# A change to a kernel

A Trainium2 kernel in raw Bass. Each change is traced through the code before it is run; then its result is given, and at the end why.

## The inputs

From the reference program:

~~~python
kernel_name = 'mk_adj_preln_d2_adj_512_3db684'
~~~

The reference program's inputs, by name, type and shape:

~~~text
x: float32 [4096, 512]
adj: float32 [4096, 4096]
L0_gnn_W: float32 [8, 512, 64]
L0_gnn_a_origin: float32 [8, 64]
L0_gnn_a_dst: float32 [8, 64]
L1_gnn_Wks: float32 [8, 512, 64]
L1_gnn_Wqs: float32 [8, 512, 64]
L1_gnn_Wvs: float32 [8, 512, 64]
L1_gnn_Wo: float32 [8, 64, 512]
~~~

## The kernel

This version passes the check below. Parts that the changes do not touch are left out, as marked.

~~~python
import concourse.bass as bass
from concourse import mybir
from contextlib import ExitStack
F32 = mybir.dt.float32
BF16 = mybir.dt.bfloat16
FP16 = mybir.dt.float16
FP8 = mybir.dt.float8e4
U8 = mybir.dt.uint8
U16 = mybir.dt.uint16
ALU = mybir.AluOpType
ACT = mybir.ActivationFunctionType
AX = mybir.AxisListType
RMAX = bass.bass_isa.ReduceOp.max
P = 128
N = 4096
D = 512
H = 8
HD = D // H
NT = N // P
FC = D // P
PAIRS = H // 2
BLK = 512
NB = N // BLK
TB = BLK // P
CH = 4
KC = NT // CH
CW = N // CH
EPS = 1e-5
HEADROOM0 = 60.0
NARROW = 9.0
MX_TOP = 32768.0
E_TOP = 16384.0
HEADROOM1 = 60.0
W_TOP = 64.0
EDGE = 2.0
EDGE_BYTE = 64
AB = 3
HALVES = 2
SB = 3
PB = 4
OB = 2
OWN = (5, 9, 11, 15, 17, 19, 25, 29, 31)
SHARED = [k for k in range(N // P) if k not in OWN]
BLOCKED = -2.0 ** 120
KB = 1024
def graph_layers(nc, x, adj, w0, a_dst, wk, wq, wv, wo, out):
    ctx = ExitStack()
    with ctx:
        def sb(name, shape, dt):
            return ctx.enter_context(nc.sbuf_tensor(name, shape, dt))
        def sem(name):
            return ctx.enter_context(nc.semaphore(name))
        adjt_dram = nc.dram_tensor("adjt_dram", [NT, P, N], U8, kind="Internal").ap()
        x1_dram = nc.dram_tensor("x1_dram", [N, D], F32, kind="Internal").ap()
        w_dram = nc.dram_tensor("w_dram", [4, P, 2 * FC * D], FP16, kind="Internal").ap()
        q_dram = nc.dram_tensor("q_dram", [NB, PAIRS, P, 2 * BLK], FP16, kind="Internal").ap()
        nodes = sb("nodes", [P, NT, D], F32)
        wide = sb("wide", [P, 96 * KB // 4], F32)
        work = sb("work", [P, 45568 // 4], F32)
        def part(region, at, nbytes, dt):
            return region[:, at // 4:(at + nbytes) // 4].bitcast(dt)
# ... lines 62 to 74 left out
        erest = part(work, 42 * KB, KB, F32).rearrange("p (t h) -> p t h", t=NT)
        adjf = part(work, 0, 16 * KB, F32).rearrange("p (c n) -> p c n", c=CH)
        edges = part(work, 16 * KB, 4 * KB, BF16).rearrange("p (b n) -> p b n", b=2)
        packed = part(work, 20 * KB, 4 * KB, U16).rearrange("p (s n) -> p s n", s=HALVES)
        turned = part(work, 24 * KB, 12 * KB, U16).rearrange("p (b g n) -> p b g n", b=AB, g=NT // 2)
        turned_bytes = part(work, 24 * KB, 12 * KB, U8).rearrange("p (b n) -> p b n", b=AB)
        adjt_bytes = part(work, 24 * KB, 12 * KB, U8).rearrange("p (b g n w) -> p b g n w", b=AB, g=NT // 2, w=2)
        adjt = part(work, 24 * KB, 12 * KB, FP8).rearrange("p (b g n w) -> p b g n w", b=AB, g=NT // 2, w=2)
        xt = part(work, 36 * KB, 4 * KB, F32).rearrange("p (b n) -> p b n", b=2)
        att0 = part(work, 42 * KB, 2 * KB, F32)
        wq_sb = part(work, 0, 8 * KB, FP16).rearrange("p (s c n) -> p s c n", s=2, c=FC)
        wk_sb = part(work, 8 * KB, 8 * KB, FP16).rearrange("p (s c n) -> p s c n", s=2, c=FC)
        wv_sb = part(work, 16 * KB, 8 * KB, FP16).rearrange("p (s c n) -> p s c n", s=2, c=FC)
        wo_sb = part(work, 24 * KB, 8 * KB, FP16).rearrange("p (s c n) -> p s c n", s=2, c=FC)
        hd = part(work, 32 * KB, 4 * KB, F32).rearrange("p (b n) -> p b n", b=2)
        keys = part(wide, 0, 64 * KB, FP16).rearrange("p (s r n) -> p s r n", s=2, r=PAIRS)
        htd = part(wide, 64 * KB, 16 * KB, FP16).rearrange("p (b s c n) -> p b s c n", b=2, s=2, c=FC)
        qst = part(wide, 80 * KB, 8 * KB, FP16).rearrange("p (r s n) -> p r s n", r=PAIRS, s=2)
        sq = part(wide, 88 * KB, 2 * KB, BF16).rearrange("p (b n) -> p b n", b=2)
        norm_max = part(wide, 90 * KB, 4 * NB * 8, F32)
        mask_all = part(wide, 64 * KB, 16 * KB, U8).rearrange("p (t k n) -> p t k n", t=TB, k=NT)
        mask = part(wide, 64 * KB, 16 * KB, U8).rearrange("p (t g n w) -> p t g n w", t=TB, g=NT // 2, w=2)
        qs = [part(wide, at * KB, 2 * KB, FP16).rearrange("p (s n) -> p s n", s=2) for at in (92, 94, 80, 82)]
        own_prob = [part(wide, at * KB, 4 * KB, F32).rearrange("p (h n) -> p h n", h=2) for at in (84, 88)]
        prob = part(work, 0, PB * 4 * KB, F32).rearrange("p (b h n) -> p b h n", b=PB, h=2)
        mask_float = part(wide, 64 * KB, 16 * KB, FP8).rearrange("p (t g n w) -> p t g n w", t=TB, g=NT // 2, w=2)
        pool_sum = part(work, 16 * KB, 4 * KB, F32).rearrange("p (h n) -> p h n", h=2)
        own_sum = part(work, 20 * KB, 4 * KB, F32).rearrange("p (h n) -> p h n", h=2)
        xo = part(work, 40 * KB, 4 * KB, F32).rearrange("p (b n) -> p b n", b=2)
        ot = part(work, 32 * KB, 8 * KB, F32).rearrange("p (r n) -> p r n", r=PAIRS)
        ot_pair = part(work, 32 * KB, 8 * KB, FP16).rearrange("p (r s n) -> p r s n", r=PAIRS, s=2)
        identf = sb("identf", [P, P], F32)
        identb = sb("identb", [P, P], BF16)
        headones = sb("headones", [P, P], BF16)
        onesf = sb("onesf", [P, P], F32)
        loops = sb("loops", [P, P], U8)
        blocker = part(work, 44 * KB, 256, BF16)
        vscale = part(work, 44 * KB + 256, 128, F32)
        stats = sb("stats", [P, TB, 6], F32)
        mv = sb("mv", [P, NT, 2], F32)
        mv1 = sb("mv1", [P, 2, 2], F32)
        mva = sb("mva", [P, TB, 2], F32)
        std = sb("std", [P, NT], F32)
        rstd = sb("rstd", [P, NT], F32)
        nmr = sb("nmr", [P, NT], F32)
        small = sb("small", [P, 60], F32)
        ext = sb("ext", [P, 2 * H + 1], F32)
        ext_all = sb("ext_all", [P, 2 * H + 1], F32)
        mabs = sb("mabs", [P, NT], F32)
# ... lines 124 to 128 left out
        wmax, wmax_all, wscale, out_over = small[:, 34:38], small[:, 48:52], small[:, 52:56], small[:, 56:57]
        nm2, nm2_all = small[:, 40:42], small[:, 42:44]
        s_prod, s_root, alpha, neg_shift = (small[:, k:k + 1] for k in (44, 45, 46, 47))
        bank = [ctx.enter_context(nc.psum_tensor(f"bank{i}", [P, BLK], F32)) for i in range(6, 8)]
        score = [ctx.enter_context(nc.psum_tensor(f"score{i}", [P, 2, BLK], F32)) for i in range(SB)]
        bank = [sc[:, e, :] for sc in score for e in range(2)] + [b[:, :] for b in bank]
        AHEAD = 2
# ... lines 136 to 150 left out
        adj_in = [sem(f"adj_in{c}") for c in range(CH)]
        c_cast, c_pack, c_first, c_mm, c_acc = (sem(n) for n in ("c_cast", "c_pack", "c_first", "c_mm", "c_acc"))
        turned_in = [[sem(f"turned_in{b}_{s}") for s in range(HALVES)] for b in range(AB)]
        blocker_ready, flipped, own_exp = sem("blocker_ready"), sem("flipped"), sem("own_exp")
        loops_ready, looped = sem("loops_ready"), sem("looped")
        xt_in = [sem(f"xt_in{u}") for u in range(2)]
        adjt_out = [sem(f"adjt_out{b}") for b in range(AB)]
        c_den, c_rden, c_att, c_x1, c_stat, c_aggr = (sem(n) for n in ("c_den", "c_rden", "c_att", "c_x1", "c_stat", "c_aggr"))
        x1_out, c_mv = sem("x1_out"), sem("c_mv")
        wq_in, wk_in, wv_in, wo_in = (sem(n) for n in ("wq_in", "wk_in", "wv_in", "wo_in"))
        w_in, w_out = sem("w_in"), sem("w_out")
        w_abs, w_max, w_inv, w_scale, w_scaled, w_hi, w_lo = (sem(n) for n in ("w_abs", "w_max", "w_inv", "w_scale", "w_scaled", "w_hi", "w_lo"))
        d_ht_hi, d_alpha = sem("d_ht_hi"), sem("d_alpha")
        d_h, d_tr, d_ht, d_v, d_vout = (sem(n) for n in ("d_h", "d_tr", "d_ht", "d_v", "d_vout"))
        d_qk, d_hi, d_lo, d_sq, d_nrm, d_nmax = (sem(n) for n in ("d_qk", "d_hi", "d_lo", "d_sq", "d_nrm", "d_nmax"))
        q_out = [sem(f"q_out{r}") for r in range(PAIRS)]
        d_nm2, d_nm2_all, d_sprod, d_root, d_shift = (sem(n) for n in ("d_nm2", "d_nm2_all", "d_sprod", "d_root", "d_shift"))
        q_in = [sem(f"q_in{r}") for r in range(PAIRS)]
        mask_in = [sem(f"mask_in{c}") for c in range(CH)]
        s_ready, s_exp, p_masked, pv_done, den_done = (sem(n) for n in ("s_ready", "s_exp", "p_masked", "pv_done", "den_done"))
        divided, ot_high = sem("divided"), sem("ot_high")
        pool_added, sums_joined = sem("pool_added"), sem("sums_joined")
        o_copied, rden_done, ot_done, wo_done, out_ready = (sem(n) for n in ("o_copied", "rden_done", "ot_done", "wo_done", "out_ready"))
        xo_in = [sem(f"xo_in{b}") for b in range(2)]
        out_stored = [sem(f"out_stored{b}") for b in range(2)]
        CONSTS = 8 + len(OWN)
        PRODUCTS = [(a, b, c) for c in range(FC) for a, b in ((0, 0), (0, 1), (1, 0))]
        STEPS = PAIRS * NT
        POOL_ADDS = len(SHARED) - 1
        def shared_place(k):
            return k // NT * len(SHARED) + SHARED.index(k % NT)
        def own_place(k):
            return k // NT * len(OWN) + OWN.index(k % NT)
        def shared_tile(place):
            return place // len(SHARED) * NT + SHARED[place % len(SHARED)]
        def own_tile(place):
            return place // len(OWN) * NT + OWN[place % len(OWN)]
        assert len(SHARED) * PAIRS % PB == 0 and len(OWN) * PAIRS % OB == 0 and all(k % 2 for k in OWN)
        LEAD = 4
        JOIN, SUM_UP, INVERT, DIVIDE, HIGH, LOW = 1, 3, (6, 8, 10, 13), 14, 16, 17
        after = {20: 0, 22: 1, 26: 2, 28: 3}
        ring = []
        for k in range(STEPS):
            ring.append(("scores", k))
            if k in after:
                ring.append(("output", after[k]))
        TOGETHER = 2
        assert len(ring) % SB == 0 and len(ring) % TOGETHER == 0
        assert all(at % TOGETHER == 1 for at, (kind, k) in enumerate(ring) if kind == "scores" and k % NT in OWN)
        def projected(g, idx, s):
            if idx < PAIRS:
                return keys[:, s, idx, bass.ds(g * BLK, BLK)]
            return qst[:, idx - PAIRS, s, :]
        x_rows = x.rearrange("(a p b) d -> a b p d", p=P, b=2)
        adj_rows = adj.rearrange("(a p b) n -> a b p n", p=P, b=2)
        out_rows = out.rearrange("(a p b) d -> a b p d", p=P, b=2)
        def settled(engine):
            engine.sem_inc(waits_passed, 1)
        block = ctx.enter_context(nc.Block())
        @block.sync
        def _(sp):
            for r in range(PAIRS):
                sp.sem_inc(q_out[r], 16)
            for g in range(NB):
                sp.dma_start(nodes[:, g * TB:(g + 1) * TB, :].rearrange("p (a b) d -> p a b d", b=2),
                             x[g * BLK:(g + 1) * BLK, :].rearrange("(a p b) d -> p a b d", p=P, b=2)).then_inc(x_in[min(g, 2 * AHEAD)], 16)
                if g == 0:
                    for c in range(FC):
# ... lines 219 to 228 left out
            def load_adj(n, c):
                sp.wait_ge(c_cast, CH * n + c + 1)
                sp.dma_start(adjf[:, c, :], adj_rows[n // 2, n % 2, :, c * CW:(c + 1) * CW]).then_inc(adj_in[c], 16)
            def load_x(t):
                if t == 1:
                    sp.wait_ge(b_val, NB)
                    sp.wait_ge(e_hi, 1)
                    sp.wait_ge(e_low, 1)
                sp.wait_ge(c_x1, t + 1)
                sp.dma_start(xt[:, t % 2, :], x_rows[t // 2, t % 2, :, :]).then_inc(xt_in[t % 2], 16)
            def store_adjt(n):
                sp.wait_ge(looped, n + 1)
                sp.dma_start(adjt_dram[n, :, :], turned_bytes[:, n % AB, :]).then_inc(adjt_out[n % AB], 16)
            def store_x1(t):
                sp.wait_ge(c_x1, 2 + t + 1)
                sp.dma_start(x1_dram[t * P:(t + 1) * P, :], nodes[:, t, :]).then_inc(x1_out, 16)
            for c in range(CH):
                load_adj(0, c)
            def store_split(m):
                sp.wait_ge(w_lo, m + 1)
                sp.dma_start(w_dram[m, :, :], wsplit[:, m, :, :].rearrange("p s n -> p (s n)")).then_inc(w_out, 16)
# ... lines 250 to 268 left out
            def load_split(dst, m, s):
                sp.dma_start(dst.rearrange("p s c n -> p (s c n)"), w_dram[m, :, :]).then_inc(s, 16)
# ... lines 271 to 282 left out
            def store_q(g, r):
                sp.wait_ge(d_lo, 2 + g * 8 + PAIRS + r + 1)
                settled(sp)
                sp.dma_start(q_dram[bass.ds(g, 1), r, :, :].rearrange("o p n -> (o p) n"),
                             qst[:, r, :, :].rearrange("p s n -> p (s n)")).then_inc(q_out[r], 16)
            def load_q(qb, r):
                sp.wait_ge(s_ready, STEPS * qb + NT * (r + 1))
                settled(sp)
                sp.dma_start(qs[r].rearrange("p s n -> p (s n)"),
                             q_dram[bass.ds(qb, 1), r, :, :].rearrange("o p n -> (o p) n")).then_inc(q_in[r], 16)
            def load_mask(qb, c):
                sp.wait_ge(p_masked, STEPS * qb + STEPS - NT + KC * (c + 1))
                settled(sp)
                sp.dma_start(mask_all[:, :, c * KC:(c + 1) * KC, :].rearrange("p t k n -> p t (k n)"),
                             adjt_dram[bass.ds(qb * TB, TB), :, c * CW:(c + 1) * CW].rearrange("t p n -> p t n")
                             ).then_inc(mask_in[c], 16)
# ... lines 299 to 313 left out
            def load_block(qb):
                load_q(qb, 0)
                load_q(qb, 1)
                load_q(qb, 2)
                for c in range(CH - 1):
                    load_mask(qb, c)
                load_q(qb, 3)
                load_mask(qb, CH - 1)
            def load_x1(qb, r):
                sp.wait_ge(out_stored[r % 2], 16 * (2 * qb + r // 2 + 1))
                settled(sp)
                sp.dma_start(xo[:, r % 2, :], x1_dram[bass.ds(qb * BLK + r * P, P), :]).then_inc(xo_in[r % 2], 16)
            def store_out(qb, r):
                sp.wait_ge(out_ready, TB * qb + r + 1)
                settled(sp)
                sp.dma_start(out_rows[bass.ds(qb * (TB // 2) + r // 2, 1), r % 2, :, :].rearrange("o p d -> (o p) d"), xo[:, r % 2, :]).then_inc(out_stored[r % 2], 16)
            def finish_block(qb):
                load_x1(qb, 0)
                load_x1(qb, 1)
                store_out(qb, 0)
                load_x1(qb, 2)
                store_out(qb, 1)
                load_x1(qb, 3)
                store_out(qb, 2)
                store_out(qb, 3)
            for b in range(2):
                sp.sem_inc(out_stored[b], 16)
            with sp.Fori(1, NB) as qb:
                load_block(qb)
                finish_block(qb - 1)
            finish_block(NB - 1)
            for b in range(2):
                sp.wait_ge(out_stored[b], 16 * (2 * NB + 1))
        @block.gpsimd
        def _(pool):
            nc.gpsimd.memset(identf[:, :], 0.0).then_inc(zeroed, 1)
            nc.gpsimd.memset(identb[:, :], 0.0).then_inc(zeroed, 1)
            nc.gpsimd.memset(onesf[:, :], 1.0).then_inc(consts_ready, 1)
            nc.gpsimd.memset(eps_c, EPS).then_inc(consts_ready, 1)
            nc.gpsimd.memset(esplit[:, :, 2, :], 0.0).then_inc(e_zero, 1)
            nc.gpsimd.memset(vscale[:, :], 1.0).then_inc(zeroed, 1)
            pool.wait_ge(zeroed, 3)
            for kt in OWN:
                nc.gpsimd.memset(vscale[:, kt:kt + 1], float(EDGE_BYTE)).then_inc(consts_ready, 1)
            for m in (identf, identb):
                nc.gpsimd.affine_select(out=m[:, :], in_=m[:, :], compare_op=ALU.not_equal, fill=1.0, base=0,
                                        pattern=[[-1, P]], channel_multiplier=1).then_inc(consts_ready, 1)
            pool.wait_ge(w_abs, 4)
            nc.gpsimd.partition_all_reduce(wmax_all, wmax, P, RMAX).then_inc(w_max, 1)
            for m in range(4):
                pool.wait_ge(w_hi, m + 1)
                nc.gpsimd.tensor_tensor(wsplit[:, m, 1, :], wf[:, m, :], wsplit[:, m, 0, :], ALU.subtract).then_inc(w_lo, 1)
            pool.wait_ge(ext_done, 3)
            nc.gpsimd.partition_all_reduce(ext_all[:, :], ext[:, :], P, RMAX).then_inc(ext_all_done, 1)
            pool.sem_inc(d_sq, 4)
            with pool.Fori(0, NB) as g:
                for idx in range(8):
                    pool.wait_ge(d_hi, g * 8 + idx + 1)
                    pool.wait_ge(d_nrm, g * 8 + idx + 1)
                    high = projected(g, idx, 0)
                    nc.gpsimd.tensor_tensor(sq[:, idx % 2, :], high, high, ALU.mult).then_inc(d_sq, 1)
            pool.wait_ge(d_nm2, 2)
            nc.gpsimd.partition_all_reduce(nm2_all, nm2, P, RMAX).then_inc(d_nm2_all, 1)
            pool.sem_inc(pool_added, POOL_ADDS)
            for qb in range(NB):
                for r in range(PAIRS):
                    pair = PAIRS * qb + r
                    for n in range(1, len(SHARED)):
                        k = r * NT + SHARED[n]
                        pool.wait_ge(p_masked, STEPS * (qb + 1) + k + 1)
                        if n == 1:
                            pool.wait_ge(sums_joined, pair + 1)
                            nc.gpsimd.tensor_tensor(pool_sum, prob[:, (shared_place(k) - 1) % PB, :, :],
                                                    prob[:, shared_place(k) % PB, :, :], ALU.add).then_inc(pool_added, 1)
                        else:
                            pool.wait_ge(pool_added, POOL_ADDS * (pair + 1) + n - 1)
                            nc.gpsimd.tensor_tensor(pool_sum, pool_sum, prob[:, shared_place(k) % PB, :, :], ALU.add).then_inc(pool_added, 1)
        @block.scalar
        def _(act):
            act.wait_ge(consts_ready, CONSTS)
            act.sem_inc(a_mx, 2)
            def std_a(g):
                act.wait_ge(aggr_done, TB * (g + 1))
                settled(act)
                nc.scalar.activation(std[:, bass.ds(g * TB, TB)], mv[:, bass.ds(g * TB, TB), 1], ACT.Sqrt, bias=eps_c).then_inc(std_done, 1)
            def norm_a(g, j):
                t = g * TB + j
                if j == 0:
                    act.wait_ge(nmr_done, g + 1)
                act.wait_ge(a_tr, t + 1)
                nc.scalar.activation(ha[:, j, :], nodes[:, bass.ds(t, 1), :].rearrange("p o d -> p (o d)"), ACT.Relu,
                                     bias=nmr[:, bass.ds(t, 1)], scale=rstd[:, bass.ds(t, 1)]).then_inc(a_h, 1)
            def block_a(g, more_stats, more, weights=()):
                if more_stats:
                    std_a(g + AHEAD)
                for j in range(TB):
# ... lines 410 to 412 left out
                    if weights:
# ... lines 414 to 417 left out
                        else:
                            act.wait_ge(w_scaled, m + 1)
                            nc.scalar.copy(wsplit[:, m, 0, :], wf[:, m, :]).then_inc(w_hi, 1)
                    act.wait_ge(a_mm, 2 + t + 1)
                    settled(act)
# ... lines 423 to 425 left out
            def turn(n, h):
                b = n % AB
                act.wait_ge(c_pack, CH * n + CH // HALVES * (h + 1))
                if n >= AB:
                    act.wait_ge(c_mm, 2 + n - AB + 1)
                    act.wait_ge(adjt_out[b], 16 * (n // AB))
                per = NT // 2 // HALVES
                nc.scalar.dma_start(turned[:, b, h * per:(h + 1) * per, :], packed[:, h, :], transpose=True).then_inc(turned_in[b][h], 16)
# ... lines 434 to 463 left out
            with act.Else():
                nc.scalar.activation(esplit_pair[:, :, 0, :], expt, ACT.Copy, scale=E_TOP).then_inc(e_hi, 1)
                for g in range(NB):
                    act.wait_ge(b_val, g + 1)
                    nc.scalar.copy(emx_pair[:, g * TB:(g + 1) * TB, 0, :], nodes[:, g * TB:(g + 1) * TB, :]).then_inc(b_hi, 1)
            for n in range(2, NT):
                for h in range(HALVES):
# ... lines 471 to 474 left out
            def norm_tile(t, j):
                act.wait_ge(d_tr, t + 1)
                nc.scalar.activation(hd[:, j % 2, :], nodes[:, bass.ds(t, 1), :].rearrange("p o d -> p (o d)"), ACT.Relu,
                                     bias=nmr[:, bass.ds(t, 1)], scale=rstd[:, bass.ds(t, 1)]).then_inc(d_h, 1)
# ... lines 479 to 481 left out
            for j in range(TB):
                norm_tile(j, j)
            def project(g, last):
                for j in range(TB):
                    t = g * TB + j
# ... lines 487 to 492 left out
                for idx in range(8):
# ... lines 494 to 497 left out
                    settled(act)
                    nc.scalar.copy(projected(g, idx, 0), bank[4 + idx % 2]).then_inc(d_hi, 1)
            with act.Fori(0, NB - 1) as g:
                project(g, False)
# ... lines 502 to 505 left out
            act.sem_inc(o_copied, 1)
            def copy_attention(qb, r, first=False):
                if r == 0 and not first:
                    act.wait_ge(wo_done, TB * qb)
                act.wait_ge(pv_done, PB + STEPS * qb + (r + 1) * NT)
                nc.scalar.copy(ot[:, r, :], bank[6]).then_inc(o_copied, 1)
            def attention_high(qb, r):
                act.wait_ge(divided, PAIRS * qb + r + 1)
                nc.scalar.copy(ot_pair[:, r, 0, :], bank[7]).then_inc(ot_high, 1)
            def flip(qb, kt):
                act.wait_ge(mask_in[kt // KC], 16 * (qb + 1))
                nc.scalar.activation(mask[:, :, kt // 2, :, kt % 2], mask[:, :, kt // 2, :, kt % 2], ACT.Copy, bias=float(EDGE_BYTE), scale=-1.0).then_inc(flipped, 1)
            def exps(qb, first):
                for at, (kind, k) in enumerate(ring):
                    if kind == "output":
                        continue
                    if k + LEAD in OWN:
                        flip(qb, k + LEAD)
                    act.wait_ge(s_ready, STEPS * (qb + 1) + k + 1)
                    sc = score[at % SB][:, :, :]
                    if k % NT in OWN:
                        place = own_place(k)
                        used = own_tile(place - OB)
                        if place >= OB or not first:
                            act.wait_ge(pv_done, PB + STEPS * qb + used + 1)
                        nc.scalar.activation(own_prob[place % OB], sc, ACT.Exp, bias=neg_shift, scale=alpha).then_inc(own_exp, 1)
                    nc.scalar.activation(sc, sc, ACT.Exp, bias=neg_shift, scale=alpha).then_inc(s_exp, 1)
                    if k % NT == 1 and k > NT:
                        copy_attention(qb, k // NT - 1, first)
                    elif k == 1 and not first:
                        copy_attention(qb - 1, PAIRS - 1)
                    if k % NT == HIGH and k > NT:
                        attention_high(qb, k // NT - 1)
                    elif k == HIGH and not first:
                        attention_high(qb - 1, PAIRS - 1)
            exps(0, True)
            for qb in range(1, NB):
                exps(qb, False)
            copy_attention(NB - 1, PAIRS - 1)
            attention_high(NB - 1, PAIRS - 1)
        @block.vector
        def _(dve):
            for e in range(2):
                for f in range(2):
                    nc.vector.memset(headones[e * HD:(e + 1) * HD, f * HD:(f + 1) * HD], float(e == f)).then_inc(consts_ready, 1)
            dve.sem_inc(a_ht, 2)
            dve.sem_inc(c_cast, CH)
            dve.sem_inc(c_acc, 2)
            dve.sem_inc(c_x1, 2)
            def stats_a(g):
                for j in range(TB):
                    t = g * TB + j
                    nc.vector.bn_stats(stats[:, j, :], nodes[:, bass.ds(t, 1), :].rearrange("p o d -> p (o d)")).then_inc(stats_done, 1)
                for j in range(TB):
                    t = g * TB + j
                    dve.wait_ge(stats_done, t + 1)
                    settled(dve)
                    nc.vector.bn_aggr(mva[:, j, :], stats[:, j, :]).then_inc(mva_done, 1)
                dve.wait_ge(mva_done, TB * (g + 1))
                nc.vector.tensor_copy(mv[:, bass.ds(g * TB, TB), :], mva[:, :, :]).then_inc(aggr_done, TB)
            def factors_a(g):
                cols = bass.ds(g * TB, TB)
                dve.wait_ge(std_done, g + 1)
                settled(dve)
                nc.vector.reciprocal(rstd[:, cols], std[:, cols]).then_inc(rstd_done, 1)
                dve.wait_ge(rstd_done, g + 1)
                settled(dve)
                nc.vector.scalar_tensor_tensor(out=nmr[:, cols], in0=mv[:, cols, 0], scalar=-1.0, in1=rstd[:, cols],
                                               op0=ALU.mult, op1=ALU.mult).then_inc(nmr_done, 1)
            def copy_ha(t, j):
                dve.wait_ge(a_tr, TB + t + 1)
                dve.wait_ge(a_mm, t + 1)
                nc.vector.tensor_copy(hta[:, j % 2, :, :], bank[j % 2].rearrange("p (c n) -> p c n", c=FC)).then_inc(a_ht, 1)
            def logits_a(t, j):
                dve.wait_ge(a_mx, 2 + t + 1)
                nc.vector.tensor_tensor(prod[:, j % 2, :], nodes[:, bass.ds(t, 1), :].rearrange("p o d -> p (o d)"),
                                        adst, ALU.mult).then_inc(a_prod, 1)
                nc.vector.tensor_reduce(mabs[:, bass.ds(t, 1)], nodes[:, bass.ds(t, 1), :].rearrange("p o d -> p (o d)"),
                                        AX.X, ALU.max, apply_absolute_value=True).then_inc(a_mabs, 1)
                dve.wait_ge(a_prod, t + 1)
                nc.vector.tensor_reduce(tall[:, bass.ds(t, 1), :].rearrange("p o h -> p (o h)"),
                                        prod[:, j % 2, :].rearrange("p (h d) -> p h d", h=H), AX.X, ALU.add).then_inc(a_t, 1)
            def block_a(g, more_stats, more, weights=()):
                if more_stats:
                    stats_a(g + AHEAD)
                for j in range(TB):
# ... lines 592 to 594 left out
                    if j >= 2 and weights:
                        m = weights[j - 2]
                        nc.vector.tensor_reduce(wmax[:, m:m + 1], wf[:, m, :], AX.X, ALU.max,
                                                apply_absolute_value=True).then_inc(w_abs, 1)
                    logits_a(t, j)
                    if j == 0 and more_stats:
# ... lines 601 to 607 left out
            def edges_of(n, c):
                dve.wait_ge(adj_in[c], 16 * (n + 1))
                if CH * n + c >= 2:
                    dve.wait_ge(c_pack, CH * n + c - 1)
                nc.vector.tensor_scalar(edges[:, c % 2, :], adjf[:, c, :], 0.0, float(EDGE_BYTE), ALU.is_gt, ALU.mult).then_inc(c_cast, 1)
            def pack(n, c):
                h, at = c // (CH // HALVES), c % (CH // HALVES)
                if n and at == 0:
                    dve.wait_ge(turned_in[(n - 1) % AB][h], 16 * ((n - 1) // AB + 1))
                dve.wait_ge(c_cast, CH + CH * n + c + 1)
                pairs = edges[:, c % 2, :].rearrange("p (n w) -> p n w", w=2)
                nc.vector.scalar_tensor_tensor(out=packed[:, h, at * (CW // 2):(at + 1) * (CW // 2)], in0=pairs[:, :, 1], scalar=256.0,
                                               in1=pairs[:, :, 0], op0=ALU.mult, op1=ALU.add).then_inc(c_pack, 1)
            def pack_tile(n):
                for c in range(CH):
                    edges_of(n, c)
                    if c:
                        pack(n, c - 1)
                pack(n, CH - 1)
# ... lines 627 to 654 left out
            def norm_factors(n):
                dve.wait_ge(std_done, n)
                nc.vector.reciprocal(rstd[:, :], std[:, :]).then_inc(rstd_done, 1)
                dve.wait_ge(rstd_done, n)
                nc.vector.scalar_tensor_tensor(out=nmr[:, :], in0=mv[:, :, 0], scalar=-1.0, in1=rstd[:, :],
                                               op0=ALU.mult, op1=ALU.mult).then_inc(nmr_done, 1)
# ... lines 661 to 681 left out
            def weigh(g):
                v = nodes[:, g * TB:(g + 1) * TB, :].rearrange("p t (h d) -> p (t h) d", h=H)
                e = expt[:, g * TB:(g + 1) * TB, :].rearrange("p t (h o) -> p (t h) o", o=1).broadcast_to([P, TB * H, HD])
                nc.vector.scalar_tensor_tensor(out=v, in0=v, scalar=mx_scale, in1=e, op0=ALU.mult, op1=ALU.mult).then_inc(b_val, 1)
            def rest(g, high, out, done):
                nc.vector.tensor_tensor(out, nodes[:, g * TB:(g + 1) * TB, :], high[:, g * TB:(g + 1) * TB, 0, :],
                                        ALU.subtract).then_inc(done, 1)
# ... lines 689 to 723 left out
            def set_loops(t):
                dve.wait_ge(c_first, t + 1)
                own = adjt_bytes[:, t % AB, t // 2, :, t % 2]
                nc.vector.tensor_tensor(own, own, loops[:, :], ALU.max).then_inc(looped, 1)
# ... lines 728 to 764 left out
            def copy_ht(g, j, u):
                t = g * TB + j
                dve.wait_ge(d_tr, 2 + t + 1)
                ht = bank[j % 2].rearrange("p (c n) -> p c n", c=FC)
                nc.vector.tensor_copy(htd[:, u, 0, :, j * P:(j + 1) * P], ht).then_inc(d_ht_hi, 1)
                dve.wait_ge(d_ht_hi, t + 1)
                nc.vector.tensor_tensor(htd[:, u, 1, :, j * P:(j + 1) * P], ht, htd[:, u, 0, :, j * P:(j + 1) * P],
                                        ALU.subtract).then_inc(d_ht, 1)
# ... lines 773 to 775 left out
            def norms(g, idx):
                kind = 1 if idx < PAIRS else 0
                dve.wait_ge(d_nrm, 2 + g * 8 + idx + 1)
                nc.vector.tensor_reduce(norm_max[:, bass.ds(g * 8 + kind * PAIRS + idx % PAIRS, 1)],
                                        bank[6 + idx % 2], AX.X, ALU.max).then_inc(d_nmax, 1)
            def project(g, u, last):
                if not last:
                    for j in range(TB):
                        copy_ht(g + 1, j, 1 - u)
                for idx in range(8):
                    dve.wait_ge(d_hi, g * 8 + idx + 1)
                    settled(dve)
                    nc.vector.tensor_tensor(projected(g, idx, 1), bank[4 + idx % 2], projected(g, idx, 0), ALU.subtract).then_inc(d_lo, 1)
                    if idx >= 2:
                        norms(g, idx - 2)
                norms(g, 6)
                norms(g, 7)
# ... lines 793 to 802 left out
            dve.wait_ge(d_nm2_all, 1)
            nc.vector.tensor_tensor(s_prod, nm2_all[:, 0:1], nm2_all[:, 1:2], ALU.mult).then_inc(d_sprod, 1)
            nc.vector.scalar_tensor_tensor(out=alpha, in0=wmax_all[:, 0:1], scalar=1.0 / (HD ** 0.5 * W_TOP * W_TOP),
                                           in1=wmax_all[:, 1:2], op0=ALU.mult, op1=ALU.mult).then_inc(d_alpha, 1)
            dve.wait_ge(d_alpha, 1)
            dve.wait_ge(d_root, 1)
            nc.vector.scalar_tensor_tensor(out=neg_shift, in0=s_root, scalar=-1.0, in1=alpha, op0=ALU.mult, op1=ALU.mult).then_inc(d_alpha, 1)
            dve.wait_ge(d_alpha, 2)
            nc.vector.tensor_scalar(neg_shift, neg_shift, HEADROOM1, 0.0, ALU.add, ALU.min).then_inc(d_shift, 1)
            dve.sem_inc(ot_done, 1)
            dve.sem_inc(sums_joined, 1)
            def add_own(qb, k, sc):
                pair = PAIRS * qb + k // NT
                if k % NT == OWN[0]:
                    dve.wait_ge(den_done, pair + 1)
                    nc.vector.tensor_scalar(own_sum, sc, float(EDGE_BYTE), None, ALU.mult).then_inc(p_masked, 1)
                else:
                    dve.wait_ge(p_masked, STEPS * (qb + 1) + own_tile(own_place(k) - 1) + 1)
                    nc.vector.scalar_tensor_tensor(out=own_sum, in0=sc, scalar=float(EDGE_BYTE), in1=own_sum,
                                                   op0=ALU.mult, op1=ALU.add).then_inc(p_masked, 1)
            def join(qb, r):
                dve.wait_ge(p_masked, STEPS * (qb + 1) + NT * r + OWN[-1] + 1)
                dve.wait_ge(pool_added, POOL_ADDS * (PAIRS * qb + r + 2))
                nc.vector.tensor_tensor(own_sum, own_sum, pool_sum, ALU.add).then_inc(sums_joined, 1)
            def invert(qb, r, j):
                if j == 0:
                    dve.wait_ge(den_done, 1 + PAIRS * qb + r + 1)
                part_of = bank[7][:, j * P:(j + 1) * P]
                nc.vector.reciprocal(part_of, part_of).then_inc(rden_done, 1)
            def divide(qb, r):
                dve.wait_ge(rden_done, TB * (PAIRS * qb + r + 1))
                dve.wait_ge(o_copied, 1 + PAIRS * qb + r + 1)
                nc.vector.tensor_tensor(bank[7], ot[:, r, :], bank[7], ALU.mult).then_inc(divided, 1)
            def attention_low(qb, r):
                dve.wait_ge(ot_high, PAIRS * qb + r + 1)
                nc.vector.tensor_tensor(ot_pair[:, r, 1, :], bank[7], ot_pair[:, r, 0, :], ALU.subtract).then_inc(ot_done, 1)
            def add_x1(qb, r, src):
                dve.wait_ge(wo_done, TB * qb + r + 1)
                dve.wait_ge(xo_in[r % 2], 16 * (2 * qb + r // 2 + 1))
                nc.vector.scalar_tensor_tensor(out=xo[:, r % 2, :], in0=src, scalar=out_over, in1=xo[:, r % 2, :],
                                               op0=ALU.mult, op1=ALU.add).then_inc(out_ready, 1)
            def masks(qb, first):
                for at, (kind, k) in enumerate(ring):
                    if kind == "output":
                        if not first:
                            add_x1(qb - 1, k, score[at % SB][:, 0, :])
                        continue
                    r, kt = k // NT, k % NT
                    if r == 0 and kt % KC == 0:
                        dve.wait_ge(mask_in[kt // KC], 16 * (qb + 1))
                    dve.wait_ge(s_exp, STEPS * qb + k + 1)
                    if kt in OWN:
                        add_own(qb, k, score[at % SB][:, :, :])
                    else:
                        place = shared_place(k)
                        used = shared_tile(place - PB)
                        if place >= PB or not first:
                            dve.wait_ge(pv_done, PB + STEPS * qb + used + 1)
                        dve.wait_ge(pool_added, POOL_ADDS * (PAIRS * qb + used // NT + 1) + max(SHARED.index(used % NT), 1))
                        nc.vector.tensor_tensor(prob[:, place % PB, :, :].rearrange("p h (t n) -> p h t n", t=TB),
                                                score[at % SB][:, :, :].rearrange("p h (t n) -> p h t n", t=TB),
                                                mask[:, :, kt // 2, :, kt % 2].unsqueeze(1).broadcast_to([P, 2, TB, P]), ALU.mult).then_inc(p_masked, 1)
                    if r or not first:
                        done = (qb, r - 1) if r else (qb - 1, PAIRS - 1)
                        if kt == JOIN:
                            join(*done)
                        if kt in INVERT:
                            invert(*done, INVERT.index(kt))
                        if kt == DIVIDE:
                            divide(*done)
                        if kt == LOW:
                            attention_low(*done)
            masks(0, True)
            for qb in range(1, NB):
                masks(qb, False)
            join(NB - 1, PAIRS - 1)
            for j in range(TB):
                invert(NB - 1, PAIRS - 1, j)
            divide(NB - 1, PAIRS - 1)
            attention_low(NB - 1, PAIRS - 1)
            for r in range(TB):
                add_x1(NB - 1, r, score[r % SB][:, 0, :])
        @block.tensor
        def _(pe):
            pe.wait_ge(consts_ready, CONSTS)
            pe.sem_inc(a_tr, TB)
            pe.sem_inc(a_mm, 2)
            pe.sem_inc(c_mm, 2)
            pe.sem_inc(d_tr, 2)
            pe.sem_inc(d_v, 2)
            pe.sem_inc(d_qk, 2)
            pe.sem_inc(d_nrm, 2)
            pe.sem_inc(s_ready, STEPS)
            def transpose_a(t, j):
                pe.wait_ge(a_h, t + 1)
                pe.wait_ge(a_ht, t + 1)
                for c in range(FC):
                    last = nc.tensor.transpose(bank[j % 2][:, c * P:(c + 1) * P], ha[:, j % TB, c * P:(c + 1) * P], identf[:, :])
                last.then_inc(a_tr, 1)
            def block_a(g, more):
                for j in range(TB):
                    t = g * TB + j
                    if more or j < 2:
                        transpose_a(t + 2, j + 2)
                    pe.wait_ge(a_ht, 2 + t + 1)
                    pe.wait_ge(a_mx, t + 1)
                    for c in range(FC):
                        last = nc.tensor.matmul(bank[2 + j % 2], hta[:, j % 2, c, :], w0_sb[:, c, :], start=c == 0, stop=c == FC - 1)
                    last.then_inc(a_mm, 1)
            transpose_a(0, 0)
            transpose_a(1, 1)
# ... lines 914 to 918 left out
            pe.wait_ge(e_zero, 1)
            def gather(t, k, first, last_k, emx_parts, e_parts, parts):
                u = t % 2
                w = adjt[:, t % AB, k // 2, :, k % 2]
                for s in range(parts):
                    nc.tensor.matmul(bank[u], w, emx_parts[:, k, s, :], start=first and s == 0, stop=last_k and s == parts - 1)
                return nc.tensor.matmul(bank[2 + u][:, 0:3 * H], w, e_parts[:, k, :, :].rearrange("p s h -> p (s h)"),
                                        start=first, stop=last_k)
            def turned_there(t, h):
                pe.wait_ge(turned_in[t % AB][h], 16 * (t // AB + 1))
            def attend_two(*how):
                pe.wait_ge(c_acc, 2)
                for g in range(NB):
                    pe.wait_ge(b_low, g + 1)
                    for t in range(2):
                        if g % (NB // HALVES) == 0:
                            turned_there(t, g // (NB // HALVES))
                        for k in range(g * TB, (g + 1) * TB):
                            last = gather(t, k, k == 0, k == NT - 1, *how)
                            if k == 1:
                                last.then_inc(c_first, 1)
                        if g == NB - 1:
                            last.then_inc(c_mm, 1)
            def attend(t, *how):
                pe.wait_ge(c_acc, t + 1)
                for h in range(HALVES):
                    turned_there(t, h)
                a = t // 2
                order = [2 * a, 2 * a + 1] + [k for k in range(NT) if k // 2 != a]
                for n, k in enumerate(order):
                    last = gather(t, k, n == 0, n == NT - 1, *how)
                    if n == 1:
                        last.then_inc(c_first, 1)
                last.then_inc(c_mm, 1)
            def attend_all(*how):
                attend_two(*how)
                for t in range(2, NT):
                    attend(t, *how)
# ... lines 957 to 962 left out
            def transpose_d(g, j):
                t = g * TB + j
                pe.wait_ge(d_h, t + 1)
                pe.wait_ge(d_ht, t + 1)
                for c in range(FC):
                    last = nc.tensor.transpose(bank[j % 2][:, c * P:(c + 1) * P], hd[:, j % 2, c * P:(c + 1) * P], identf[:, :])
                last.then_inc(d_tr, 1)
            def norm(g, idx):
                pe.wait_ge(d_sq, 4 + g * 8 + idx + 1)
                pe.wait_ge(d_nmax, g * 8 + idx + 1)
                nc.tensor.matmul(bank[6 + idx % 2], headones[:, :], sq[:, idx % 2, :], start=True, stop=True).then_inc(d_nrm, 1)
# ... lines 974 to 1016 left out
            def scores(qb, k, buf):
                r, kt = k // NT, k % NT
                if kt == 0:
                    pe.wait_ge(q_in[r], 16 * (qb + 1))
                for n, (ks, s) in enumerate(((0, 0), (0, 1), (1, 0))):
                    for e in range(2):
                        rows = slice(e * HD, (e + 1) * HD)
                        last = nc.tensor.matmul(score[buf][:, e, :], keys[rows, ks, r, kt * P:(kt + 1) * P],
                                                qs[r][rows, s, :], start=n == 0, stop=n == 2 and kt not in OWN)
                if kt not in OWN:
                    last.then_inc(s_ready, 1)
            def block_out(qb, k, buf):
                r, kt = k // NT, k % NT
                if r == 0:
                    pe.wait_ge(flipped, len(OWN) * qb + OWN.index(kt) + 1)
                    settled(pe)
                for e in range(2):
                    for f in range(2):
                        cols = slice(f * HD, (f + 1) * HD)
                        last = nc.tensor.matmul(score[buf][cols, e, :], blocker[:, cols], mask_float[:, :, kt // 2, :, kt % 2], start=False, stop=True)
                last.then_inc(s_ready, 1)
            def output(qb, r, buf):
                pe.wait_ge(ot_done, 1 + PAIRS * (qb + 1))
                for n, (os, ws, c) in enumerate(PRODUCTS):
                    last = nc.tensor.matmul(score[buf][:, 0, :], ot_pair[:, c, os, r * P:(r + 1) * P], wo_sb[:, ws, c, :],
                                            start=n == 0, stop=n == len(PRODUCTS) - 1)
                last.then_inc(wo_done, 1)
            def values(qb, k):
                r, kt = k // NT, k % NT
                if kt == 0:
                    pe.wait_ge(o_copied, PAIRS * qb + r + 1)
                if kt in OWN:
                    place = own_place(k)
                    pe.wait_ge(own_exp, len(OWN) * PAIRS * qb + place + 1)
                    p = own_prob[place % OB]
                else:
                    pe.wait_ge(p_masked, STEPS * (qb + 1) + k + 1)
                    p = prob[:, shared_place(k) % PB, :, :]
                for e in range(2):
                    last = nc.tensor.matmul(bank[6][e * HD:(e + 1) * HD, :],
                                            nodes[:, kt, (2 * r + e) * HD:(2 * r + e + 1) * HD],
                                            p[:, e, :], start=kt == 0, stop=kt == NT - 1)
                last.then_inc(pv_done, 1)
            def denominators(qb, r):
                pe.wait_ge(ot_done, PAIRS * qb + r + 1)
                pe.wait_ge(sums_joined, 1 + PAIRS * qb + r + 1)
                for e in range(2):
                    last = nc.tensor.matmul(bank[7][e * HD:(e + 1) * HD, :], onesf[:, 0:HD], own_sum[:, e, :], start=True, stop=True)
                last.then_inc(den_done, 1)
            def slot_free(qb, first, at):
                before, k = ring[at - SB]
                if before == "scores":
                    if at >= SB or not first:
                        pe.wait_ge(p_masked, STEPS * (qb + 1 if at >= SB else qb) + k + 1)
                elif not first:
                    pe.wait_ge(out_ready, TB * (qb - 1) + k + 1)
            def place(qb, first, at):
                kind, k = ring[at]
                if kind == "scores":
                    scores(qb, k, at % SB)
                elif not first:
                    output(qb - 1, k, at % SB)
            def gather(qb, first, at):
                kind, k = ring[at]
                if kind != "scores" or at < 0 and first:
                    return
                of = qb if at >= 0 else qb - 1
                values(of, k)
                if k % NT == SUM_UP and k > NT:
                    denominators(of, k // NT - 1)
                elif k == SUM_UP and not first:
                    denominators(of - 1, PAIRS - 1)
            def attention(qb, first):
                for at in range(0, len(ring), TOGETHER):
                    for a in range(at, at + TOGETHER):
                        slot_free(qb, first, a)
                        place(qb, first, a)
                    if ring[at + 1][0] == "scores" and ring[at + 1][1] % NT in OWN:
                        block_out(qb, ring[at + 1][1], (at + 1) % SB)
                    for a in range(at - TOGETHER, at):
                        gather(qb, first, a)
            attention(0, True)
            for qb in range(1, NB):
                attention(qb, False)
            for at in range(-TOGETHER, 0):
                values(NB - 1, ring[at][1])
            denominators(NB - 1, PAIRS - 1)
            for r in range(TB):
                if r >= SB:
                    pe.wait_ge(out_ready, TB * (NB - 1) + r - SB + 1)
                output(NB - 1, r, r % SB)
_INS = ["x", "adj", "L0_gnn_W", "L0_gnn_a_dst", "L1_gnn_Wks", "L1_gnn_Wqs", "L1_gnn_Wvs", "L1_gnn_Wo"]
def kernel(x, adj, L0_gnn_W, L0_gnn_a_origin, L0_gnn_a_dst, L1_gnn_Wks, L1_gnn_Wqs, L1_gnn_Wvs, L1_gnn_Wo):
    import numpy as _np
    import concourse.bacc as _bacc
    from concourse import mybir as _mybir
    from concourse.bass_utils import run_bass_kernel_spmd as _run
    given = dict(zip(_INS, (x, adj, L0_gnn_W, L0_gnn_a_dst, L1_gnn_Wks, L1_gnn_Wqs, L1_gnn_Wvs, L1_gnn_Wo)))
    nc = _bacc.Bacc("TRN2", target_bir_lowering=False, num_devices=1)
    arrays, args = {}, []
    for name in _INS:
        a = _np.ascontiguousarray(given[name])
        arrays[f"in_{name}_dram"] = a
        args.append(nc.dram_tensor(f"in_{name}_dram", a.shape, _mybir.dt.from_np(a.dtype), kind="ExternalInput").ap())
    out = nc.dram_tensor("out_0_dram", (N, D), F32, kind="ExternalOutput").ap()
    graph_layers(nc, *args, out)
    r = _run(nc, [arrays], core_ids=[0])
    return r.results[0]["out_0_dram"]
~~~

## The check

Each version is built for the chip and then run in the instruction-level simulator with its race detector on. The run must end, and the outputs must be finite and agree with the reference within bounds. A version can fail by a data race, a semaphore race, a deadlock, NaN or inf, wrong values, a read of memory that it has not written, or a refusal by the build. The simulator fills memory that was never written with NaN and refuses most reads of bytes that still belong to an earlier tile.

## Change 1, to the kernel above

~~~diff
--- before.py
+++ after.py
@@ -96,6 +96,8 @@
         mask = part(wide, 64 * KB, 16 * KB, U8).rearrange("p (t g n w) -> p t g n w", t=TB, g=NT // 2, w=2)
         qs = [part(wide, at * KB, 2 * KB, FP16).rearrange("p (s n) -> p s n", s=2) for at in (92, 94, 80, 82)]
         own_prob = [part(wide, at * KB, 4 * KB, F32).rearrange("p (h n) -> p h n", h=2) for at in (84, 88)]
+        last_values = part(wide, 84 * KB, 2 * KB, F32)
+        xo_last = part(wide, 88 * KB, 4 * KB, F32).rearrange("p (b n) -> p b n", b=2)
         prob = part(work, 0, PB * 4 * KB, F32).rearrange("p (b h n) -> p b h n", b=PB, h=2)
         mask_float = part(wide, 64 * KB, 16 * KB, FP8).rearrange("p (t g n w) -> p t g n w", t=TB, g=NT // 2, w=2)
         pool_sum = part(work, 16 * KB, 4 * KB, F32).rearrange("p (h n) -> p h n", h=2)
@@ -172,6 +174,8 @@
         pool_added, sums_joined = sem("pool_added"), sem("sums_joined")
         o_copied, rden_done, ot_done, wo_done, out_ready = (sem(n) for n in ("o_copied", "rden_done", "ot_done", "wo_done", "out_ready"))
         xo_in = [sem(f"xo_in{b}") for b in range(2)]
+        xo_last_in = [sem(f"xo_last_in{b}") for b in range(2)]
+        last_divided, last_high, last_low = sem("last_divided"), sem("last_high"), sem("last_low")
         out_stored = [sem(f"out_stored{b}") for b in range(2)]
         CONSTS = 8 + len(OWN)
         PRODUCTS = [(a, b, c) for c in range(FC) for a, b in ((0, 0), (0, 1), (1, 0))]
@@ -341,7 +345,17 @@
             with sp.Fori(1, NB) as qb:
                 load_block(qb)
                 finish_block(qb - 1)
-            finish_block(NB - 1)
+            load_x1(NB - 1, 0)
+            load_x1(NB - 1, 1)
+            sp.wait_ge(pv_done, PB + STEPS * NB)
+            for r in range(2, TB):
+                row = (NB - 1) * BLK + r * P
+                sp.dma_start(xo_last[:, r % 2, :], x1_dram[row:row + P, :]).then_inc(xo_last_in[r % 2], 16)
+            store_out(NB - 1, 0)
+            store_out(NB - 1, 1)
+            for r in range(2, TB):
+                sp.wait_ge(out_ready, TB * (NB - 1) + r + 1)
+                sp.dma_start(out_rows[(NB - 1) * (TB // 2) + r // 2, r % 2, :, :], xo_last[:, r % 2, :]).then_inc(out_stored[r % 2], 16)
             for b in range(2):
                 sp.wait_ge(out_stored[b], 16 * (2 * NB + 1))
         @block.gpsimd
@@ -541,8 +555,12 @@
             exps(0, True)
             for qb in range(1, NB):
                 exps(qb, False)
-            copy_attention(NB - 1, PAIRS - 1)
-            attention_high(NB - 1, PAIRS - 1)
+            act.wait_ge(pv_done, PB + STEPS * NB)
+            nc.scalar.copy(last_values, bank[6]).then_inc(o_copied, 1)
+            for j in range(TB):
+                cols = slice(j * P, (j + 1) * P)
+                act.wait_ge(last_divided, j + 1)
+                nc.scalar.copy(ot_pair[:, PAIRS - 1, 0, cols], last_values[:, cols]).then_inc(last_high, 1)
         @block.vector
         def _(dve):
             for e in range(2):
@@ -875,13 +893,34 @@
             masks(0, True)
             for qb in range(1, NB):
                 masks(qb, False)
-            join(NB - 1, PAIRS - 1)
+            def divide_last(j):
+                cols = slice(j * P, (j + 1) * P)
+                dve.wait_ge(rden_done, TB * (PAIRS * NB - 1) + j + 1)
+                dve.wait_ge(o_copied, 1 + PAIRS * NB)
+                nc.vector.tensor_tensor(last_values[:, cols], last_values[:, cols], bank[7][:, cols], ALU.mult).then_inc(last_divided, 1)
+            def low_last(j):
+                cols = slice(j * P, (j + 1) * P)
+                dve.wait_ge(last_high, j + 1)
+                nc.vector.tensor_tensor(ot_pair[:, PAIRS - 1, 1, cols], last_values[:, cols], ot_pair[:, PAIRS - 1, 0, cols],
+                                        ALU.subtract).then_inc(last_low, 1)
+            def add_x1_last(r):
+                dve.wait_ge(wo_done, TB * (NB - 1) + r + 1)
+                if r < 2:
+                    dve.wait_ge(xo_in[r], 16 * (2 * (NB - 1) + 1))
+                else:
+                    dve.wait_ge(xo_last_in[r - 2], 16)
+                rows = xo[:, r, :] if r < 2 else xo_last[:, r - 2, :]
+                nc.vector.scalar_tensor_tensor(out=rows, in0=score[r // 2][:, r % 2, :], scalar=out_over, in1=rows,
+                                               op0=ALU.mult, op1=ALU.add).then_inc(out_ready, 1)
             for j in range(TB):
                 invert(NB - 1, PAIRS - 1, j)
-            divide(NB - 1, PAIRS - 1)
-            attention_low(NB - 1, PAIRS - 1)
-            for r in range(TB):
-                add_x1(NB - 1, r, score[r % SB][:, 0, :])
+                if j:
+                    low_last(j - 1)
+                divide_last(j)
+            add_x1_last(0)
+            low_last(TB - 1)
+            for r in range(1, TB):
+                add_x1_last(r)
         @block.tensor
         def _(pe):
             pe.wait_ge(consts_ready, CONSTS)
@@ -1100,11 +1139,29 @@
                 attention(qb, False)
             for at in range(-TOGETHER, 0):
                 values(NB - 1, ring[at][1])
-            denominators(NB - 1, PAIRS - 1)
+            def output_last(r, pairs):
+                products = [p for p in PRODUCTS if p[2] in pairs]
+                for n, (os, ws, c) in enumerate(products):
+                    last = nc.tensor.matmul(score[r // 2][:, r % 2, :], ot_pair[:, c, os, r * P:(r + 1) * P], wo_sb[:, ws, c, :],
+                                            start=n == 0 and c == 0, stop=n == len(products) - 1 and c == PAIRS - 1)
+                return last
+            def denominators_last(sums, first):
+                for e in range(2):
+                    last = nc.tensor.matmul(bank[7][e * HD:(e + 1) * HD, :], onesf[:, 0:HD], sums[:, e, :], start=first, stop=not first)
+                return last
+            pe.wait_ge(p_masked, STEPS * (NB + 1))
+            pe.wait_ge(out_ready, TB * (NB - 1))
+            pe.wait_ge(ot_done, PAIRS * NB)
+            output_last(0, range(PAIRS - 1))
+            denominators_last(own_sum, True)
+            output_last(1, range(PAIRS - 1))
+            pe.wait_ge(pool_added, POOL_ADDS * (PAIRS * NB + 1))
+            denominators_last(pool_sum, False).then_inc(den_done, 1)
+            output_last(2, range(PAIRS - 1))
+            output_last(3, range(PAIRS - 1))
             for r in range(TB):
-                if r >= SB:
-                    pe.wait_ge(out_ready, TB * (NB - 1) + r - SB + 1)
-                output(NB - 1, r, r % SB)
+                pe.wait_ge(last_low, r + 1)
+                output_last(r, (PAIRS - 1,)).then_inc(wo_done, 1)
 _INS = ["x", "adj", "L0_gnn_W", "L0_gnn_a_dst", "L1_gnn_Wks", "L1_gnn_Wqs", "L1_gnn_Wvs", "L1_gnn_Wo"]
 def kernel(x, adj, L0_gnn_W, L0_gnn_a_origin, L0_gnn_a_dst, L1_gnn_Wks, L1_gnn_Wqs, L1_gnn_Wvs, L1_gnn_Wo):
     import numpy as _np
~~~

### Trace

1. The diff, hunk by hunk.
   - Views: `last_values` (wide, 84 to 86 KB) and `xo_last` (wide, 88 to 92 KB), over `own_prob[0]` and `own_prob[1]`.
   - Semaphores: `xo_last_in[0..1]`, `last_divided`, `last_high`, `last_low`.
   - sync: the last `finish_block` is unrolled. Rows 2 and 3 load into `xo_last` after a `pv_done` wait, and their stores increment `out_stored`.
   - scalar: the last copy goes from `bank[6]` to `last_values`, and the fp16 high part is made in four column pieces.
   - vector: the last `join` is gone; invert, divide, low and add run piecewise.
   - tensor: the last denominators accumulate `own_sum` then `pool_sum` in `bank[7]`. The last outputs go to `score[r // 2][:, r % 2, :]`, first over pairs 0 to 2 and then over pair 3.

2. Do the new views overlap live bytes? `own_prob` has its last reader in `values`, which ends with `pv_done`. NB = 8 and STEPS = 128, so the old last `copy_attention` waited for PB + 128·7 + 4·32 = 4 + 1024. The new waits are `PB + STEPS * NB`, also 1028, which is every increment. Scalar writes `last_values` and sync loads `xo_last` only behind that wait. PE waited on `own_exp` before each such read, so the scalar writes of those bytes come earlier too. `qs` lies at 80 to 84 and 92 to 96 KB, outside both views. Closed.

3. Who writes `xo_last` before vector reads it? The loads for r = 2 and 3 increment `xo_last_in[0]` and `[1]` by 16, and `add_x1_last` waits 16 on `xo_last_in[r - 2]`. The index matches r % 2. For r = 0 and 1 the wait on `xo_in[r]` is 16·15, which is 14 loads over seven blocks plus one. `load_x1(NB - 1, r)` supplies the fifteenth after its `out_stored` wait.

4. Could two stores in flight on one `out_stored` confuse a wait? `store_out(NB-1, 0)` and the r = 2 store both increment `out_stored[0]`, and nothing waits between them. The Trainium skill's DMA page warns that partial counts of two DMAs can meet an intermediate wait. The only wait after them is 16·17: one seed plus 16 stores, so it needs every increment. The earlier `load_x1` waits precede these stores on sync. Their sources are separate buffers. Closed.

5. Denominators. `denominators_last(own_sum, True)` runs after `p_masked >= 128·9`. `values` waits from `STEPS * (qb + 1) + k + 1`, which implies a seed of 128, so 1152 is the full total. The last tile, kt = 31, is in OWN, so the last increment belongs to `add_own`; `own_sum` is complete. `pool_sum` is read after `POOL_ADDS * 33`, the same count that the removed join used for qb = 7, r = 3.

6. Is `bank[7]` free at that point? `ot_done >= 32`: a seed of 1 and 31 `attention_low` calls (pairs 0 to 30) give 32. The last of these follows `ot_high`, so both scalar and vector are finished with the bank. The two start matmuls cover partitions 0 to 63 and 64 to 127. By the Trainium skill's PSUM page, a start clears bits over the bank times the quadrants written, so these do not disturb each other. The second set has start False and adds; the matmuls between them target `score` banks. `den_done` rises once, to the 33 that `invert` needs, as before.

7. Does dropping the last join starve pool? Its largest wait is `sums_joined >= 32`, and the seed plus joins for pairs 0 to 30 makes 32. The last `divided`, `ot_high` and `ot_done` increments also vanish; their printed waits for the last pair vanish with them.

8. Output accumulation. For pairs 0 to 2, the first product has n = 0 and c = 0, so start is True; stop is False throughout. With `(3,)`, c is 3, so start is False on all three products and stop falls on the last. Row blocks 0 to 3 occupy four distinct 2 KiB banks: score[0] halves 0 and 1, score[1] halves 0 and 1. No second start touches an open group's bank.

9. Are those banks free? The full `p_masked` covers all vector reads, each behind `s_exp` from scalar. `out_ready >= 28` covers the outputs of block 6 added in the ring. Operands `ot_pair[:, 0..2]` are complete by `ot_done >= 32`.

10. The pieces of pair 3. Vector runs invert 0, divide 0, invert 1, low 0, divide 1, invert 2, low 1, divide 2, invert 3, low 2, divide 3, add 0, low 3, adds 1 to 3. `divide_last(j)` waits `rden_done >= 124 + j + 1`, the count of invert j, so the same-engine read after write has a semaphore. It also waits `o_copied >= 33`: a seed and 32 copies. Scalar waits `last_divided >= j + 1` before reading columns j; low waits `last_high`; PE waits `last_low >= r + 1`. Thus both halves of columns r reach PE in order. While scalar reads piece j, vector writes piece j + 1, which is disjoint.

11. Could that order lock up? Add 0 needs `wo_done >= 29`, which needs `last_low >= 1`, given by low 0 well before. Low 3 follows add 0, and PE's output 3 waits for low 3 only after outputs 0 to 2 have been issued. Sync's `pv_done` wait depends on no later store. There is no cycle.

12. Does scalar overwrite `ot_pair[:, 3]` while block 6's outputs still read it? In block 7, `copy_attention` with r = 0 waited `wo_done >= 28` on scalar. The vector write of the low half follows `last_high`. Closed there.

13. Legality. `divide_last` has one PSUM input; `low_last` has two SBUF inputs, both from partition 0; `add_x1_last` reads one PSUM bank. While vector reads one score bank, PE writes another. The piece slices are 128 fp32 or fp16 columns, aligned. The DMA loads have 128 partitions. Five more semaphores add to roughly 94 printed ones and those in the omitted lines 136 to 150; that total cannot be formed, to be held against the 256 on the core, of which some are reserved.

14. No fault was found. The riskiest access is the early reuse of `own_prob` bytes by `last_values` and `xo_last`; `act.wait_ge(pv_done, PB + STEPS * NB)` and its twin on sync close it. The split accumulation groups are next, closed by the `start` expression. The seeds lie partly in omitted lines, yet each new threshold equals a full count used by the earlier code. The forecast is a pass.

Verdict before the run: it passes the check (chance of passing: 90 in 100).

### Result

The version passed the check. It also gave the right result on a Trainium2 chip.

## Why change 1 passed

A near version failed with a data race:

~~~text
PsumBankConflict: PSUM bank conflict (core 0): Activation READ(bank7) and the earlier DVE WRITE(bank7) both use PSUM bank 1, partitions 0-31, and nothing orders them: the earlier instruction is DVE instruction #2274 and engine Activation is only synchronized with DVE instructions through #2273.
Prior Instruction I-13669 : DVE Reciprocal out=[dt.float32@bank7_set+128:[[512, 128], [1, 128]]] in=[dt.float32@bank7_set+128:[[512, 128], [1, 128]]]  update:S[rden_done]++1
Current Instruction I-6819 : ACT TensorCopy wait:S[last_divided]>=1 out=[dt.float16@work_set+19456:[[22784, 128], [1, 128]]] in=[dt.float32@bank7_set:[[512, 128], [1, 128]]]  update:S[last_high]++1
~~~

From that version to this one:

~~~diff
--- before.py
+++ after.py
@@ -561,5 +561,5 @@
                 cols = slice(j * P, (j + 1) * P)
                 act.wait_ge(last_divided, j + 1)
-                nc.scalar.copy(ot_pair[:, PAIRS - 1, 0, cols], bank[7][:, cols]).then_inc(last_high, 1)
+                nc.scalar.copy(ot_pair[:, PAIRS - 1, 0, cols], last_values[:, cols]).then_inc(last_high, 1)
         @block.vector
         def _(dve):
@@ -898,9 +898,9 @@
                 dve.wait_ge(rden_done, TB * (PAIRS * NB - 1) + j + 1)
                 dve.wait_ge(o_copied, 1 + PAIRS * NB)
-                nc.vector.tensor_tensor(bank[7][:, cols], last_values[:, cols], bank[7][:, cols], ALU.mult).then_inc(last_divided, 1)
+                nc.vector.tensor_tensor(last_values[:, cols], last_values[:, cols], bank[7][:, cols], ALU.mult).then_inc(last_divided, 1)
             def low_last(j):
                 cols = slice(j * P, (j + 1) * P)
                 dve.wait_ge(last_high, j + 1)
-                nc.vector.tensor_tensor(ot_pair[:, PAIRS - 1, 1, cols], bank[7][:, cols], ot_pair[:, PAIRS - 1, 0, cols],
+                nc.vector.tensor_tensor(ot_pair[:, PAIRS - 1, 1, cols], last_values[:, cols], ot_pair[:, PAIRS - 1, 0, cols],
                                         ALU.subtract).then_inc(last_low, 1)
             def add_x1_last(r):
~~~

The risk lies in `bank[7]` while scalar and vector work piecewise. Vector runs `invert(NB - 1, PAIRS - 1, j)` for j = 1 straight after `divide_last(0)`, and that reciprocal writes columns 128 to 255 of `bank[7]`. Scalar waits only on `last_divided >= 1` before it copies piece 0, so the two may run together.

The PSUM page states the deciding rule: two engines may not use one bank and quadrant at once, even at disjoint columns. The message enforces the same rule.

The near version put the divided piece back into `bank[7][:, cols]`, and scalar read it there. Its message names exactly this pair: DVE `Reciprocal` I-13669 on `bank7_set+128` and ACT `TensorCopy` I-6819 on `bank7_set`, with `last_divided>=1` ordering scalar only through #2273, one instruction short of the reciprocal, #2274.

Here `divide_last` writes `last_values[:, cols]` in SBUF, and the scalar copy and `low_last` read it there. After `den_done` reaches 33 only vector touches `bank[7]`, and scalar's one earlier PSUM read in this tail is `bank[6]`. Pieces in SBUF need only be disjoint, and they are.

The trace in hindsight. The forecast was right, but the riskiest place was only partly covered. Step 6 frees `bank[7]` before the last denominators. Step 10 closes the pieces with "While scalar reads piece j, vector writes piece j + 1, which is disjoint". For `last_values` that is false: `divide_last(j + 1)` comes after `low_last(j)`, which waits for `last_high >= j + 1`, so scalar has already read piece j by then. What vector may write meanwhile is piece j + 1 of `bank[7]`, by the reciprocal, and there disjoint columns would not suffice; no step says that scalar stays out of `bank[7]` while later reciprocals write it.

Step 4, "nothing waits between them", is false: `out_ready` waits stand between the two stores; only a wait on `out_stored` is absent. Step 14, "each new threshold equals a full count used by the earlier code", is false: `rden_done` waits for 125, 126 and 127 are partial, as are the first waits on `last_divided`.

Step 5's `p_masked` seed and step 6's `den_done` seed rest on left-out lines; the pass agrees with them.

To carry over. When a step on a PSUM bank is cut into column pieces shared by two engines, check every overlapping access by bank and quadrant, since disjoint columns do not separate them. Moving the handed-over piece to SBUF leaves disjoint bytes as the test.
